# A change to a kernel

A Trainium2 kernel in raw Bass. Each change is traced through the code before it is run; then its result is given, and at the end why.

## The inputs

From the reference program:

~~~python
kernel_name = 'mk_gnn_preln_d1_gnn_r8_0468a0'
_drawn_inputs = setup_inputs
def setup_inputs(seed: int=0):
    np.random.seed(seed)
    _w = jnp.asarray
    def _rec_inputs():
        import jax
        import jax.numpy as jnp
        _gk = jax.random.key(seed)
        x = -0.0003713 + 1 * jax.random.normal(jax.random.fold_in(_gk, 1), (12500, 128), jnp.float32)
        _s = jax.random.randint(jax.random.fold_in(_gk, 2), (100000,), 0, 12500, jnp.int32)
        _d = jax.random.randint(jax.random.fold_in(_gk, 3), (100000,), 0, 12500, jnp.int32)
        _loop = jnp.arange(12500, dtype=jnp.int32)
        src = jnp.concatenate([_s, _d, _loop])
        dst = jnp.concatenate([_d, _s, _loop])
        _o = jnp.argsort(dst, stable=True)
        src = src[_o]
        dst = dst[_o]
        return (x, src, dst)
    x, src, dst = _rec_inputs()
    def _L0_gnn_setup():
        import jax, jax.numpy as jnp
        import numpy as np
        N = 12500
        E = 75000
        D_IN = 128
        D = 128
        L = 3
        def gru_cell(m, h, w_ih, w_hh, b_ih, b_hh):
            gi = m @ w_ih.T + b_ih
            gh = h @ w_hh.T + b_hh
            ir, iz, inn = jnp.split(gi, 3, axis=-1)
            hr, hz, hn = jnp.split(gh, 3, axis=-1)
            r = jax.nn.sigmoid(ir + hr)
            z = jax.nn.sigmoid(iz + hz)
            n = jnp.tanh(inn + r * hn)
            return (1.0 - z) * n + z * h
        key = jax.random.key(seed)
        ks = jax.random.split(key, 10)
        s = 1.0 / np.sqrt(D)
        x = jax.random.normal(ks[0], (N, D_IN), dtype=jnp.float32)
        edge_index = jax.random.randint(ks[1], (2, E), 0, N, dtype=jnp.int64)
        lin_w = jax.random.normal(ks[2], (D, D_IN), dtype=jnp.float32) * (1.0 / np.sqrt(D_IN))
        lin_b = jnp.zeros((D,), dtype=jnp.float32)
        weight = jax.random.normal(ks[3], (L, D, D), dtype=jnp.float32) * s
        w_ih = jax.random.normal(ks[4], (3 * D, D), dtype=jnp.float32) * s
        w_hh = jax.random.normal(ks[5], (3 * D, D), dtype=jnp.float32) * s
        b_ih = jnp.zeros((3 * D,), dtype=jnp.float32)
        b_hh = jnp.zeros((3 * D,), dtype=jnp.float32)
        return {'x': x, 'lin_w': lin_w, 'lin_b': lin_b, 'weight': weight, 'w_ih': w_ih, 'w_hh': w_hh, 'b_ih': b_ih, 'b_hh': b_hh, 'edge_index': edge_index}
    _L0_gnn_all = _L0_gnn_setup()
    _L0_gnn_in = {k: v for k, v in _L0_gnn_all.items() if k in ('lin_w', 'lin_b', 'weight', 'w_ih', 'w_hh', 'b_ih', 'b_hh')}
    del _L0_gnn_all
    return {'x': x, 'src': src, 'dst': dst, 'L0_gnn_lin_w': _L0_gnn_in['lin_w'], 'L0_gnn_lin_b': _L0_gnn_in['lin_b'], 'L0_gnn_weight': _L0_gnn_in['weight'], 'L0_gnn_w_ih': _L0_gnn_in['w_ih'], 'L0_gnn_w_hh': _L0_gnn_in['w_hh'], 'L0_gnn_b_ih': _L0_gnn_in['b_ih'], 'L0_gnn_b_hh': _L0_gnn_in['b_hh']}
def setup_inputs(seed=0):
    import zlib
    import numpy as np
    out = dict(_drawn_inputs(seed))
    spreads = {'L0_gnn_lin_b': (0.0, 0.1), 'L0_gnn_b_ih': (0.0, 0.1), 'L0_gnn_b_hh': (0.0, 0.1)}
    factors = {}
    for name, (base, spread) in spreads.items():
        noise = np.random.default_rng([zlib.crc32(name.encode()), seed]).standard_normal(out[name].shape)
        drawn = base * np.exp(spread * noise) if base else spread * noise
        out[name] = jnp.asarray(drawn.astype(out[name].dtype))
    for name, factor in factors.items():
        out[name] = (out[name] * factor).astype(out[name].dtype)
    return out
~~~

## The kernel

This version passes the check below. Parts that the changes do not touch are left out, as marked.

~~~python
from contextlib import ExitStack
import concourse.bass as bass
from concourse import mybir
P = 128
LAYERS = 3
EPS = 1e-5
TN = 256
TB = TN // P
QC = 4
QE = QC * P
W = 36
SQ = 26
DQ = 12
GQ = SQ - DQ
HB = 7
SLW = 256
RW = 2 * HB * W
# ... lines 18 to 30 stand in the diff
BUILD_SPARE = 2
MARGIN = 2.5
# ... lines 33 to 36 left out
PTN = 512
PTB = PTN // P
PRO = 5
ALU = mybir.AluOpType
ACT = mybir.ActivationFunctionType
AX_X = mybir.AxisListType.X
F32 = mybir.dt.float32
# ... lines 44 to 56 stand in the diff
    NB = NODES // P
    ROUNDS = NB // (2 * HB)
    SLICES = 2 * ROUNDS
    PASSES = NPAD // (PTN * PRO)
    NQ = src.shape[1] // QC
    NSB = NQ // SQ
    AGG = NODES + W
    assert NPAD % (PTN * PRO) == 0 and NQ % SQ == 0 and out.shape[0] % TN == 0 and NB % (2 * HB) == 0
    assert NPAD >= NODES and NT <= P and NQ <= 512 and PASSES >= 2
    GSB = GQ // 2
    G_STEPS = NSB * GSB
    KD = int(NSB * FIRST_DENSE)
    KG = NSB - KD
    TURN = KG * SQ // 2
    STEPS = [TURN + KD * GSB, G_STEPS, G_STEPS]
# ... lines 72 to 75 left out
    PARTS = NB // (2 * HB)
    BUILD_ORDER = list(range(KG, NSB)) + list(range(KG))
    DENSE_OF = [list(range(KG, NSB)), list(range(NSB)), list(range(NSB))]
    DENSE0 = [0, KD, KD + NSB]
    DENSE_FROM = [TURN, 0, 0]
    def quads_of(layer, s):
# ... lines 82 to 84 left out
        first = SQ * (DENSE_OF[layer][0] + i // GSB) + DQ + 2 * (i % GSB)
# ... lines 86 to 89 left out
    def quads_by(s):
        done = rounds_by(s)
        return 0 if done == 0 else min((done - 1) // ROUNDS + 2, BUILDS)
    def blocks_by(layer, s):
        count = len(DENSE_OF[layer]) * NB
        steps = STEPS[layer] - DENSE_FROM[layer] - EARLY[layer]
# ... lines 96 to 101 stand in the diff
        quads = min(NQ, int(bound(t)) + 1)
        last = quads - 1
        k, offset = last // SQ, last % SQ
        i = k - DENSE_OF[layer][0]
        if i < 0:
            return last // 2
        begun = DENSE_FROM[layer] + i * GSB
# ... lines 109 to 123 left out
    def dense_done(layer, s):
        done = sum(1 for i in range(len(DENSE_OF[layer])) if superblock_step(layer, i) < s)
        return DQ * (DENSE0[layer] + done)
    with ExitStack() as ctx:
        def sb(name, shape, dt=F32):
            return ctx.enter_context(nc.sbuf_tensor(name, shape, dt))
# ... lines 130 to 139 stand in the diff
        pc = sb("pieces_out", [P, TB, MW], BF16)
        edge_src = sb("edge_src", [P, NQ * QC], I32)
        edge_rel = sb("edge_rel", [P, NQ * QC])
        wih = sb("wih", [P, 3 * P])
        whh = sb("whh", [P, 3 * P])
        wmsg = sb("wmsg", [P, (LAYERS - 1) * P])
        ident = sb("ident", [P, P])
        onehot = sb("onehot", [P, 3, 2 * QC, W], BF16)
# ... lines 148 to 154 left out
        psum = ctx.enter_context(nc.psum_tensor("psum", [P, 8, PTN], F32))
# ... lines 156 to 165 left out
        def f32_at(reg, byte, n):
            return reg[:, byte // 4:byte // 4 + n]
        def i32_at(reg, byte, n):
            return reg[:, byte // 4:byte // 4 + n].bitcast(I32)
        def half_at(reg, byte, n, dt):
            return reg[:, byte // 4:byte // 4 + n // 2].bitcast(dt)
# ... lines 172 to 233 stand in the diff
        rstd = sb("rstd", [P, PRO * PTB])
        s_w = sem("weights_loaded")
# ... lines 236 to 238 left out
        s_iota = sem("iotas_made")
# ... lines 240 to 249 left out
        s_agg0 = sem("aggT_zero")
        s_xl = [sem(f"x_loaded_{i}") for i in range(PASSES)]
# ... lines 252 to 260 left out
        s_m0 = sem("first_messages_ready")
        s_p10 = sem("first_messages_top_piece")
# ... lines 263 to 268 stand in the diff
        s_rows = [sem(f"rows_gathered_{r}") for r in range(RING)]
        s_started = sem("steps_started")
# ... lines 271 to 286 left out
        s_p1 = sem("top_piece_ready")
        s_left = sem("messages_left_psum")
# ... lines 289 to 294 stand in the diff
        s_pad = sem("count_buffers_padded")
# ... lines 296 to 300 left out
        s_ast = [sem(f"counts_stored_{b}") for b in range(EVSLOTS)]
# ... lines 302 to 307 stand in the diff
        s_xX = sem("extra_onehots_ready")
# ... lines 309 to 315 left out
        MSG = psum[:, 3, 0:TN]
        def window(n, q):
            return psum[:, 4 + n % 2, q * W:(q + 1) * W]
        def tile_rows(dram, row0, n=TN):
            return dram[row0:row0 + n, :].rearrange("(b p) d -> p b d", p=P)
        def blocks(ap):
            return ap.rearrange("p (b d) -> p b d", d=P)
        def staggered(*stages, between=None):
            for step in range(PRO + len(stages) - 1):
                if step == PRO and between:
                    between()
                for k, stage in enumerate(stages):
                    if 0 <= step - k < PRO:
                        stage(step - k)
        def prologue_scratch_free(engine):
# ... lines 331 to 336 stand in the diff
        block = ctx.enter_context(nc.Block())
        @block.sync
        def _(sp):
            for i in range(PASSES):
                sp.dma_start(blocks(xp[:, i * PRO * PTN:(i + 1) * PRO * PTN]), tile_rows(x, i * PRO * PTN, PRO * PTN)
                             ).then_inc(s_xl[i], 16)
                if i == 0:
                    sp.dma_start(lin, lin_wT).then_inc(s_w, 16)
                    sp.dma_start(bias[:, 6:7], lin_b).then_inc(s_w, 16)
                    sp.dma_start(wmsg0, weight[0]).then_inc(s_w, 16)
                    for k in range(1, LAYERS):
                        sp.dma_start(wmsg[:, (k - 1) * P:k * P], weight[k]).then_inc(s_w, 16)
                    sp.dma_start(wih[:], w_ihT).then_inc(s_w, 16)
                    sp.dma_start(whh[:], w_hhT).then_inc(s_w, 16)
                    sp.dma_start(bias[:, 0:3], b_ih).then_inc(s_w, 16)
                    sp.dma_start(bias[:, 3:6], b_hh).then_inc(s_w, 16)
            sp.dma_start(dst_i, dst).then_inc(s_dstl, 16)
            sp.dma_start(edge_src[:], src).then_inc(s_src, 16)
            for i in range(PASSES):
                def h0_out(s):
                    t = i * PRO + s
                    sp.wait_ge(s_h0, t + 1)
# ... lines 359 to 388 stand in the diff
                sp.dma_start(counts[BUILD_ORDER[j // DQ], 2 * i:2 * i + 2, :, j % DQ, :].rearrange("s p w -> p s w"),
# ... lines 390 to 412 stand in the diff
            nc.gpsimd.memset(ident[:], 0.0).then_inc(s_const, 1)
            pool.wait_ge(s_const, 1)
            nc.gpsimd.affine_select(out=ident[:], in_=ident[:], compare_op=ALU.not_equal, fill=1.0, base=0,
                                    pattern=[[-1, P]], channel_multiplier=1).then_inc(s_const, 1)
            nc.gpsimd.iota(iota_i, [[1, RW]], base=0, channel_multiplier=0).then_inc(s_const, 1)
# ... lines 418 to 424 stand in the diff
                nc.gpsimd.tensor_copy(pc0[:, s, :, P:2 * P], blocks(r10[:, b, :])).then_inc(s_p20, 1)
                pool.wait_ge(s_p20, t + 1)
                nc.gpsimd.tensor_tensor(pc0[:, s, :, 2 * P:3 * P], blocks(r10[:, b, :]), pc0[:, s, :, P:2 * P],
                                        ALU.subtract).then_inc(s_p30, 1)
            pool.wait_ge(s_ext, 2)
            nc.gpsimd.partition_all_reduce(allext.rearrange("p k g -> p (k g)"),
                                           extremes.rearrange("p k g -> p (k g)"), P, RMAX).then_inc(s_allext, 1)
            prologue_scratch_free(pool)
            pool.wait_ge(s_src, 16)
            for layer in range(LAYERS):
                if layer:
                    pool.wait_ge(s_mst, 16 * NT * layer)
# ... lines 437 to 452 left out
        def _(act):
            act.wait_ge(s_const, 6)
            act.wait_ge(s_w, 16 * (7 + LAYERS - 1))
# ... lines 456 to 459 left out
            for i in range(PASSES):
                def relu_of(s):
                    act.wait_ge(s_xT, i * PRO + s + 1)
                    nc.scalar.activation(u[:, s, :], psum[:, s % 2, :], ACT.Relu).then_inc(s_u, 1)
                def h0_of(s):
# ... lines 465 to 467 left out
                    nc.scalar.activation(h0[:, s, :], psum[:, 2 + s % 2, :], ACT.Identity, bias=bias[:, 6:7]
                                         ).then_inc(s_h0, 1)
                def top_of(s):
                    act.wait_ge(s_m0, i * PRO + s + 1)
# ... lines 472 to 481 stand in the diff
                    act.wait_ge(s_h, g - STATES + 1)
                if layer:
                    act.wait_ge(s_hst, 16 * (g - NT + 1))
                act.dma_start(hbuf[g % STATES], states[:, t * TN:(t + 1) * TN]).then_inc(s_hl[g % STATES], 16)
# ... lines 486 to 494 left out
            def candidate(layer, t):
# ... lines 496 to 498 left out
                if layer < LAYERS - 1:
                    nc.scalar.activation(blocks(aggT[:, t * TN:(t + 1) * TN]),
                                         ident[:].unsqueeze(1).to_broadcast([P, TB, P]), ACT.Copy, scale=0.0
# ... lines 502 to 507 stand in the diff
                if layer == LAYERS - 1:
                    return
# ... lines 510 to 517 stand in the diff
                    act.wait_ge(s_left, g + 1)
                    nc.scalar.copy(pc[:, :, P:2 * P], blocks(r1)).then_inc(s_p2, 1)
            def store(layer, t):
                g = layer * NT + t
                if layer < LAYERS - 1:
                    act.wait_ge(s_p3, g + 1)
                    act.dma_start(tile_rows(messages[layer + 1], t * TN), pc[:]).then_inc(s_mst, 16)
# ... lines 525 to 538 stand in the diff
                    store(layer, tiles_at[s - LOW_LAG[layer]])
            def evacuate(r):
                act.wait_ge(s_bld, r + 1)
                if r >= EVSLOTS:
                    act.wait_ge(s_ast[r % EVSLOTS], 16 * (r // EVSLOTS))
                nc.scalar.copy(ev[r % EVSLOTS][:, :, 0:HB * W],
                               psum[:, COUNT_BANKS[r % 3], 0:RW].rearrange("p (s w) -> p s w", w=HB * W)).then_inc(s_ev, 1)
# ... lines 546 to 549 left out
            act.wait_ge(s_pad, EVSLOTS)
# ... lines 551 to 567 left out
            act.wait_ge(s_outst, 16 * NT)
        @block.tensor
        def _(pe):
            pe.wait_ge(s_w, 16 * (7 + LAYERS - 1))
            pe.wait_ge(s_const, 2)
            for i in range(PASSES):
# ... lines 574 to 578 left out
                def transposes(s):
                    pe.wait_ge(s_xn, i * PRO + s + 1)
                    bank_read(s_u, s)
                    for b in range(PTB):
                        mm = nc.tensor.transpose(psum[:, s % 2, b * P:(b + 1) * P], xn[:, s, b * P:(b + 1) * P],
# ... lines 584 to 590 left out
                def messages_of(s):
# ... lines 592 to 596 left out
                    for b in range(PTB):
                        mm = nc.tensor.matmul(psum[:, 4 + s % 4, b * P:(b + 1) * P], h0[:, s, b * P:(b + 1) * P],
                                              wmsg0, start=True, stop=True)
# ... lines 600 to 603 left out
            for c in range(QC):
                mm = nc.tensor.matmul(psum[0:1, 0, 0:NQ], small[:, 16:17], outside.rearrange(
# ... lines 606 to 614 left out
            def next_messages(layer, t):
# ... lines 616 to 618 left out
                for b in range(TB):
                    cols = slice(b * P, (b + 1) * P)
                    if layer == LAYERS - 1:
                        mm = nc.tensor.transpose(MSG[:, cols], hnew[:, cols], ident[:])
                    else:
                        mm = nc.tensor.matmul(MSG[:, cols], hnew[:, cols], wmsg[:, layer * P:(layer + 1) * P],
                                              start=True, stop=True)
                mm.then_inc(s_m, 1)
# ... lines 627 to 644 left out
            def sum_chunk(n, i):
                h, c = i // QC, i % QC
                for k in range(PIECES):
                    mm = nc.tensor.matmul(window(n, h), rows[:, n % RING, i, k * P:(k + 1) * P],
                                          onehot[:, n % 3, i, :], start=(c == 0 and k == 0),
# ... lines 650 to 657 stand in the diff
                if r == 0:
# ... lines 659 to 662 left out
                for k, c in enumerate(SUBORDER):
                    n = 2 * HB * SUBW[c]
                    x_round = xs[j % 2][c][:, n * i:n * (i + 1)].rearrange("p (b w) -> p b w", w=SUBW[c])
                    mm = nc.tensor.matmul(by_block[:, :, SUBLOW[c]:SUBLOW[c] + SUBW[c]], blocks_oh[j % 2][:, c, :],
                                          x_round, start=(k == 0), stop=True, skip_group_check=(k > 0))
                mm.then_inc(s_bld, 1)
            def dense_block(layer, d):
                k, b = d // NB, d % NB
# ... lines 671 to 679 stand in the diff
                    pe.wait_ge(s_ev, BUILD_ROUNDS)
# ... lines 681 to 690 stand in the diff
                    mm.then_inc(s_dense, 1)
# ... lines 692 to 694 left out
            pe.sem_inc(s_xd, 1)
# ... lines 696 to 702 stand in the diff
                            with pe.Fori(0, windows):
                                for i in range(ROUNDS):
                                    pe.reg_add(rounds_done, rounds_done, 1)
                                    pe.wait_ge(s_xX, pe.snap(rounds_done))
                                    for c in range(QC):
                                        mm = nc.tensor.matmul(psum[:, 6, 0:RW], xlo[:, c, :], xx[:, c, :],
                                                              start=(c == 0), stop=(c == QC - 1))
# ... lines 710 to 721 stand in the diff
            pe.wait_ge(s_flags, 1)
# ... lines 723 to 750 left out
        def _(dve):
# ... lines 752 to 757 stand in the diff
                                        ALU.subtract).then_inc(s_r10, 1)
            for i in range(PASSES):
# ... lines 760 to 788 left out
            nc.vector.tensor_copy(edge_rel[:], dst_i).then_inc(s_dst, 1)
# ... lines 790 to 834 left out
            nc.vector.tensor_scalar(tile_bound, tile_bound, NQ / NODES, MARGIN, ALU.mult, ALU.add).then_inc(s_plan, 1)
            dve.wait_ge(s_plan, 9 + QC)
            nc.vector.tensor_tensor(needed[0:NT, :], needed[0:NT, :], tile_bound[0:NT, :], ALU.is_gt).then_inc(s_late, 1)
# ... lines 838 to 846 left out
            nc.vector.tensor_reduce(small[0:1, 12:13], lowest[0:1, :], AX_X, ALU.max).then_inc(s_plan, 1)
            dve.wait_ge(s_laterow, 16)
            nc.vector.tensor_reduce(small[0:1, 13:14], plan[0:1, 1, 0:NT].bitcast(F32), AX_X, ALU.max).then_inc(s_plan, 1)
# ... lines 850 to 852 left out
            nc.vector.tensor_copy(plan[:, 1, :], lowest[0:1, :]).then_inc(s_plan, 1)
# ... lines 854 to 859 left out
            nc.vector.tensor_scalar(per_superblock(split_i), dense_src, P - 1, None, ALU.bitwise_and).then_inc(s_keys, 1)
            dve.wait_ge(s_keys, 1)
            nc.vector.tensor_copy(los, split_i).then_inc(s_keys, 1)
# ... lines 863 to 866 left out
            def chunk_of(ap, c, quads):
                return ap.rearrange("p (s q c) -> p s q c", q=quads, c=QC)[:, :, 0:DQ, c]
            for c in range(QC):
# ... lines 870 to 876 stand in the diff
            rounds_done = dve.alloc_register("extra_rounds_dve")
# ... lines 878 to 884 left out
            def extra_windows(layer):
# ... lines 886 to 891 stand in the diff
                            low = dve.value_load(plan[0:1, 0, bass.ds(q, 1)], min_val=0, max_val=NODES - 1)
                            dve.reg_mov(extra_low, low)
# ... lines 894 to 907 left out
                            with dve.Fori(0, windows):
# ... lines 909 to 915 left out
                                for i in range(ROUNDS):
# ... lines 917 to 923 left out
                                    nc.vector.tensor_copy(xcount, psum[:, 6, 0:RW]).then_inc(s_xA, 1)
                                dve.reg_add(all_rounds, rounds_done, 1)
                                dve.wait_ge(s_xd, dve.snap(all_rounds))
                                cols = aggT[:, bass.ds(dve.snap(extra_low, min_val=0, max_val=NODES), W)]
# ... lines 928 to 947 left out
            def add_step(layer, s, n):
                first = quads_of(layer, s)[0]
# ... lines 950 to 957 left out
                if s == 0 and layer:
                    dve.wait_ge(s_zero, NT * layer)
                if dense_done(layer, s):
                    dve.wait_ge(s_dadd, dense_done(layer, s))
                for h, q in enumerate(quads_of(layer, s)):
                    cols = aggT[:, bass.ds(lows[q], W)]
                    if n or h:
                        dve.wait_ge(s_add, 2 * n + h)
                    nc.vector.tensor_tensor(cols, cols, window(n, h), ALU.add).then_inc(s_add, 1)
            def add_superblock(layer, i, s):
                kg, k = DENSE0[layer] + i, DENSE_OF[layer][i]
                dve.wait_ge(s_dsum, kg + 1)
                dve.wait_ge(s_add, added(layer, s + 1))
                for half in range(2):
                    count = DQ // 2
                    values = lows_of(SQ * k + half * count, count)
                    for j in range(count):
                        q = half * count + j
                        cols = aggT[:, bass.ds(values[j], W)]
                        if kg or q:
                            dve.wait_ge(s_dadd, DQ * kg + q)
                        nc.vector.tensor_tensor(cols, cols, psum[:, 6 + kg % 2, q * W:(q + 1) * W], ALU.add
                                                ).then_inc(s_dadd, 1)
            def first_rest(layer, t):
# ... lines 982 to 987 stand in the diff
                    dve.wait_ge(s_xres, 16 * (t + 1))
                    if t:
                        dve.wait_ge(s_outst, 16 * t)
                    nc.vector.tensor_tensor(mst, MSG, xres, ALU.add).then_inc(s_left, 1)
# ... lines 992 to 1006 left out
            def blend_state(layer, g):
                dve.wait_ge(s_n, g + 1)
                nc.vector.tensor_tensor(blend, hbuf[g % STATES], gn, ALU.subtract).then_inc(s_blend, 1)
# ... lines 1010 to 1013 left out
                if g:
                    dve.wait_ge(s_m, g)
                    dve.wait_ge(s_hst, 16 * min(g, NT * (LAYERS - 1)))
# ... lines 1017 to 1019 left out
            def block_onehot(j):
                if j >= 2:
                    dve.wait_ge(s_bld, ROUNDS * (j - 1))
# ... lines 1023 to 1027 left out
            def quad_onehot(j):
                block_onehot(j)
                for c in range(QC):
                    col = quad_column(j) + c
                    made = nc.vector.tensor_scalar(xs[j % 2][c], iota_x[:, 0:NB * SUBW[c]], keys[:, col:col + 1],
# ... lines 1033 to 1039 stand in the diff
                    nc.vector.tensor_scalar(iota_x[:, k * RW:k * RW + wide_by], iota_hi[:, 0:wide_by],
                                            float(k * RW), None, ALU.add).then_inc(s_xiota, 1)
                for b in range(EVSLOTS):
                    nc.vector.memset(ev[b], 0.0).then_inc(s_pad, 1)
                dve.wait_ge(s_xiota, -(-XIOTA // RW))
# ... lines 1045 to 1048 left out
            def tile_phases(layer, tiles_at, s):
                if s - 1 in tiles_at:
                    blend_state(layer, layer * NT + tiles_at[s - 1])
                if s - 3 in tiles_at and LOW_LAG[layer] == 3:
                    low_piece(layer, tiles_at[s - 3])
                if s - 2 in tiles_at:
# ... lines 1055 to 1063 stand in the diff
                        counting_buffers()
                    if s < STEPS[layer] and n + 2 < TOTAL:
                        later = layer if s + 2 < STEPS[layer] else layer + 1
                        make_onehot(later, n + 2 - STEP0[later], n + 2)
                    tile_phases(layer, tiles_at, s)
                    if layer == 0 and s < STEPS[0]:
                        for j in range(quads_by(s), quads_by(s + 1)):
                            quad_onehot(j)
                    for i in range(len(DENSE_OF[layer])):
                        if superblock_step(layer, i) == s:
# ... lines 1074 to 1079 stand in the diff
                    dve.sem_inc(s_xdone, 1)
                with dve.If(late < 1):
# ... lines 1082 to 1086 left out
def kernel(x, src, dst, L0_gnn_lin_w, L0_gnn_lin_b, L0_gnn_weight, L0_gnn_w_ih, L0_gnn_w_hh, L0_gnn_b_ih,
# ... lines 1088 to 1092 left out
    N, D = x.shape
    E = src.shape[0]
    nodes_unit = 2 * HB * P
    tiles = -(-N // nodes_unit) * nodes_unit
    whole = -(-tiles // (PTN * PRO)) * PTN * PRO
# ... lines 1098 to 1101 left out
    def by_quad(a, pad):
        whole = np.full(edges, pad, np.int32)
# ... lines 1104 to 1107 left out
    arrays = {
# ... lines 1109 to 1112 left out
        "lin_b": columns(L0_gnn_lin_b),
        "weight": np.ascontiguousarray(L0_gnn_weight),
        "w_ihT": np.ascontiguousarray(np.asarray(L0_gnn_w_ih).T),
        "w_hhT": np.ascontiguousarray(np.asarray(L0_gnn_w_hh).T),
# ... lines 1117 to 1127 stand in the diff
    gated_graph_layers(nc, **args)
    r = run_bass_kernel_spmd(nc, [{f"in_{n}": a for n, a in arrays.items()}], core_ids=[0])
    return r.results[0]["out_rows"][:N]
~~~

## The check

Each version is built for the chip and then run in the instruction-level simulator with its race detector on. The run must end, and the outputs must be finite and agree with the reference within bounds. A version can fail by a data race, a semaphore race, a deadlock, NaN or inf, wrong values, a read of memory that it has not written, or a refusal by the build. The simulator fills memory that was never written with NaN and refuses most reads of bytes that still belong to an earlier tile.

## Change 1, to the kernel above

~~~diff
--- before.py
+++ after.py
@@ -18,13 +18,14 @@
 RING = 4
 PIECES = 3
 MW = PIECES * P
-ABUF = 4
+ABUF = 3
+UBUF = 2
+HALVES = 2
 SUBLOW = (0, 0, 11, 19)
 SUBW = (12, 19, 17, 17)
 SUBORDER = (1, 3, 0, 2)
 EVSLOTS = 8
 COUNT_BANKS = (6, 7, 1)
-HELD = 4
 EARLY = (2, 4, 4)
 FIRST_DENSE = 3 / 8
 BUILD_FROM = 6
@@ -44,13 +45,15 @@
 I32 = mybir.dt.int32
 BF16 = mybir.dt.bfloat16
 F16 = mybir.dt.float16
+F32R = mybir.dt.float32r
 DVE_E = mybir.EngineType.DVE
 RMAX = bass.bass_isa.ReduceOp.max
 FAR = 1 << 20
 FARKEY = 1.0e5
 OUTSIDE = 65536.0
 ON_CHIP = "the plan is made on the chip from node numbers below the number of rows"
-def gated_graph_layers(nc, x, src, dst, lin_wT, lin_b, weight, w_ihT, w_hhT, b_ih, b_hh, out, messages, states, counts):
+def gated_graph_layers(nc, x, src, dst, lin_wT, lin_b, weight, w_ihT, w_hhT, b_ih, b_hh, out, messages, plain, states,
+                       counts):
     NPAD = x.shape[0]
     NT = out.shape[0] // TN
     NODES = NT * TN
@@ -96,6 +99,28 @@
         return min(max(s - DENSE_FROM[layer], 0) * count // steps, count)
     def superblock_step(layer, i):
         return next(s for s in range(STEPS[layer]) if blocks_by(layer, s + 1) >= (i + 1) * NB)
+    def last_step(v):
+        used, j = v // SLICES, v % SLICES
+        layer = max(l for l in range(LAYERS) if DENSE0[l] <= used)
+        d = (used - DENSE0[layer]) * NB + (j + 1) * HB - 1
+        return layer, next(s for s in range(STEPS[layer]) if blocks_by(layer, s + 1) > d)
+    def first_step(v):
+        used, j = v // SLICES, v % SLICES
+        layer = max(l for l in range(LAYERS) if DENSE0[l] <= used)
+        d = (used - DENSE0[layer]) * NB + j * HB
+        return layer, next(s for s in range(STEPS[layer]) if blocks_by(layer, s + 1) > d)
+    def slices_made_at():
+        head, tail = {}, {}
+        for v in range((DENSE0[-1] + NSB) * SLICES):
+            layer, begun = first_step(v)
+            if v < UBUF or last_step(v - UBUF)[0] < layer:
+                head.setdefault((layer, DENSE_FROM[layer]), []).append(v)
+            elif last_step(v - UBUF)[1] == begun:
+                tail.setdefault((layer, begun), []).append(v)
+            else:
+                head.setdefault((layer, last_step(v - UBUF)[1] + 1), []).append(v)
+        return head, tail
+    SLICES_AT_HEAD, SLICES_AT_TAIL = slices_made_at()
     def bound(t):
         return NQ / NODES * TN * (t + 1) + MARGIN
     def ready_after(layer, t):
@@ -130,10 +155,14 @@
         def sem(name):
             return ctx.enter_context(nc.semaphore(name))
         aggT = sb("aggT", [P, AGG])
-        PB = max(NB * MW * 2, NPAD * 4 + 2 * PRO * PTN * 4 + 8 * P + 4 * RW)
-        region = sb("pieces_region", [P, PB // 4])
-        SBYTES = ABUF * DQ * SLW * 2
-        stage_r = sb("stage_region", [P, SBYTES // 4])
+        ST0 = NB * P * 4
+        XP = NPAD * 4
+        DI = NQ * QC * 4
+        DI0 = XP + 8 * P
+        PB = max(ST0 + ABUF * DQ * SLW * 2, DI0 + DI + 16 * NQ + 4 * RW + 4 * NQ)
+        region = sb("messages_region", [P, PB // 4])
+        wide_counts = sb("wide_counts", [P, UBUF, DQ, HB * W], F32R)
+        halves = sb("message_halves", [P, UBUF, HB, HALVES * P], F32R)
         ring_r = sb("ring_region", [P, RING * 8 * MW // 2])
         temps = sb("temps", [P, 10 * TN])
         third = sb("third_state_tile", [P, TN])
@@ -172,62 +201,61 @@
         hbuf = [temps[:, b * TN:(b + 1) * TN] for b in range(2)] + [third[:]]
         gr, gz, gn, npre, blend, hnew, r1, xres = (temps[:, (2 + b) * TN:(3 + b) * TN] for b in range(8))
         mst = r1
-        res = half_at(region, 0, NB * MW, BF16).rearrange("p (b d) -> p b d", d=MW)
+        res = f32_at(region, 0, NB * P).rearrange("p (b d) -> p b d", d=P)
         first_two = [(SUBLOW[c], SUBLOW[c] + SUBW[c]) for c in SUBORDER[:2]]
         XIOTA = NB * max(SUBW)
         assert first_two[0][0] == 0 and first_two[0][1] == first_two[1][0] and first_two[1][1] == W and XIOTA <= 2048
         AB = DQ * SLW * 2
-        stage = [half_at(stage_r, b * AB, DQ * SLW, F16).rearrange("p (q w) -> p q w", w=SLW) for b in range(ABUF)]
+        stage = [half_at(region, ST0 + b * AB, DQ * SLW, F16).rearrange("p (q w) -> p q w", w=SLW)
+                 for b in range(ABUF)]
         rows = half_at(ring_r, 0, RING * 8 * MW, BF16).rearrange("p (r c d) -> p r c d", c=8, d=MW)
-        XP = NPAD * 4
         xp = f32_at(region, 0, NPAD)
-        xn = f32_at(region, XP, PRO * PTN).rearrange("p (s n) -> p s n", n=PTN)
-        u = f32_at(region, XP + PRO * PTN * 4, PRO * PTN).rearrange("p (s n) -> p s n", n=PTN)
-        PREST = XP + 2 * PRO * PTN * 4
-        lin = f32_at(region, PREST, P)
-        wmsg0 = f32_at(region, PREST + 4 * P, P)
-        iota_i = i32_at(region, PREST + 8 * P, RW)
-        assert PREST + 8 * P + 4 * RW <= PB
+        lin = f32_at(region, XP, P)
+        wmsg0 = f32_at(region, XP + 4 * P, P)
+        m0 = aggT[:, 0:PRO * PTN].rearrange("p (s n) -> p s n", n=PTN)
+        xn = aggT[:, PRO * PTN:2 * PRO * PTN].rearrange("p (s n) -> p s n", n=PTN)
+        u = aggT[:, 2 * PRO * PTN:3 * PRO * PTN].rearrange("p (s n) -> p s n", n=PTN)
+        BORROWED = 3 * PRO * PTN
+        assert BORROWED <= AGG and BORROWED % P == 0
         h0 = temps[:, 0:PRO * PTN].rearrange("p (s n) -> p s n", n=PTN)
         pc0 = half_at(ring_r, 0, PRO * PTB * MW, BF16).rearrange("p (s b d) -> p s b d", b=PTB, d=MW)
         R10 = PRO * PTB * MW * 2
         r10 = f32_at(ring_r, R10, 4 * PTN).rearrange("p (s n) -> p s n", n=PTN)
         assert R10 + 4 * PTN * 4 <= RING * 8 * MW * 2
-        DI = NQ * QC * 4
-        dst_i = i32_at(stage_r, 0, NQ * QC)
-        real_dst = f32_at(stage_r, 0, NQ * QC)
-        extremes = f32_at(stage_r, DI, 2 * NQ).rearrange("p (k g) -> p k g", k=2)
-        allext = f32_at(stage_r, DI + 8 * NQ, 2 * NQ).rearrange("p (k g) -> p k g", k=2)
-        lowest = f32_at(stage_r, DI + 16 * NQ, NQ)
-        needs = f32_at(stage_r, DI + 20 * NQ, NQ)
-        group_i = i32_at(stage_r, DI + 24 * NQ, NQ)
-        group_f = f32_at(stage_r, DI + 28 * NQ, NQ)
-        PL = DI + 32 * NQ
+        dst_i = i32_at(region, DI0, NQ * QC)
+        real_dst = f32_at(region, DI0, NQ * QC)
+        EX0 = DI0 + DI
+        extremes = f32_at(region, EX0, 2 * NQ).rearrange("p (k g) -> p k g", k=2)
+        allext = f32_at(region, EX0 + 8 * NQ, 2 * NQ).rearrange("p (k g) -> p k g", k=2)
+        iota_i = i32_at(region, EX0 + 16 * NQ, RW)
+        group_f = f32_at(region, EX0 + 16 * NQ + 4 * RW, NQ)
+        lowest = f32_at(region, ST0, NQ)
+        needs = allext[:, 0, :]
+        group_i = onehot[:].rearrange("p a b c -> p (a b c)")[:, 0:2 * NQ].bitcast(I32)
         DC = BUILDS * QC
-        assert 8 * DC <= DI
-        keys = f32_at(stage_r, 0, DC)
-        los = f32_at(stage_r, 4 * DC, DC)
-        split_i = i32_at(stage_r, PL, DC)
-        blocks_oh = [half_at(stage_r, DI + b * QC * P * 2, QC * P, BF16
+        assert 8 * DC <= DI and 4 * DC <= 8 * NQ and ST0 + 4 * NQ <= DI0 and 4 * NQ <= 3 * 2 * QC * W * 2
+        keys = f32_at(region, DI0, DC)
+        los = f32_at(region, DI0 + 4 * DC, DC)
+        split_i = i32_at(region, EX0, DC)
+        XB = NB * sum(SUBW) * 2
+        xs = [[half_at(region, b * XB + NB * sum(SUBW[:c]) * 2, NB * SUBW[c], BF16)
+               for c in range(QC)] for b in range(2)]
+        iota_x = half_at(region, 2 * XB, XIOTA, F16)
+        LO0 = 2 * XB + 2 * XIOTA
+        blocks_oh = [half_at(region, LO0 + b * QC * P * 2, QC * P, BF16
                              ).rearrange("p (c w) -> p c w", w=P) for b in range(2)]
-        assert PL + 4 * DC <= SBYTES
-        XS0 = HELD * 2 * HB * MW * 2
-        XB = NB * sum(SUBW) * 2
-        xs = [[half_at(region, XS0 + b * XB + NB * sum(SUBW[:c]) * 2, NB * SUBW[c], BF16)
-               for c in range(QC)] for b in range(2)]
-        iota_x = half_at(region, XS0 + 2 * XB, XIOTA, F16)
-        assert XS0 + 2 * XB + 2 * XIOTA <= NB * MW * 2
-        EV0 = DI + 2 * QC * P * 2
-        ev = [half_at(stage_r, EV0 + b * 2 * SLW * 2, 2 * SLW, F16).rearrange("p (s w) -> p s w", w=SLW)
+        EV0 = LO0 + 2 * QC * P * 2
+        ev = [half_at(region, EV0 + b * 2 * SLW * 2, 2 * SLW, F16).rearrange("p (s w) -> p s w", w=SLW)
               for b in range(EVSLOTS)]
-        assert EV0 + EVSLOTS * 2 * SLW * 2 <= SBYTES
+        assert EV0 + EVSLOTS * 2 * SLW * 2 <= ST0
         outside = real_dst
         span = needs[0:1, :]
         span_i = group_i[0:1, :]
         xx = half_at(temps, 2 * TN * 4, QC * RW, BF16).rearrange("p (c w) -> p c w", w=RW)
         xlo = half_at(temps, 2 * TN * 4 + QC * RW * 2, QC * P, BF16).rearrange("p (c w) -> p c w", w=P)
         assert QC * RW * 2 + QC * P * 2 <= 5 * TN * 4
-        xcount = half_at(temps, 8 * TN * 4, RW, F16)
+        xcount = f32_at(temps, 8 * TN * 4, RW)
+        m32 = xres
         bn = sb("bn", [P, PRO * PTB, 6])
         meanvar = sb("meanvar", [P, PRO * PTB, 2])
         std = sb("std", [P, PRO * PTB])
@@ -263,6 +291,8 @@
         s_r10 = sem("first_messages_rest")
         s_p20 = sem("first_messages_middle_piece")
         s_p30 = sem("first_messages_low_piece")
+        s_p320 = sem("first_messages_whole")
+        s_plain0 = [sem(f"first_whole_messages_stored_{s}") for s in range(PRO)]
         s_h0T = [sem(f"h0_stored_{s}") for s in range(PRO)]
         s_m0st = [sem(f"first_messages_stored_{s}") for s in range(PRO)]
         s_brz = sem("bias_rz_ready")
@@ -289,6 +319,8 @@
         s_p2 = sem("middle_piece_ready")
         s_p3 = sem("low_piece_ready")
         s_mst = sem("messages_stored")
+        s_m32 = sem("messages_whole_ready")
+        s_plain = sem("whole_messages_stored")
         s_xres = sem("residual_loaded")
         s_outst = sem("out_stored")
         s_res = [sem(f"pieces_loaded_{i}") for i in range(PARTS)]
@@ -302,6 +334,9 @@
         s_al = [sem(f"counts_loaded_{b}") for b in range(ABUF)]
         s_dense = sem("count_slices_used")
         s_dsum = sem("superblock_summed")
+        s_wide = sem("count_slices_widened")
+        s_high = sem("high_halves_ready")
+        s_low = sem("low_halves_ready")
         s_dadd = sem("superblock_sums_added")
         s_xrel = sem("extra_key_steps")
         s_xquad = sem("extra_quads_prepared")
@@ -331,6 +366,15 @@
             for s in range(PRO):
                 engine.wait_ge(s_h0T[s], 16 * PASSES)
                 engine.wait_ge(s_m0st[s], 16 * PASSES)
+                engine.wait_ge(s_plain0[s], 16 * PASSES)
+        def slice_used(engine, v):
+            if v < 0:
+                return
+            k, j = v // SLICES, v % SLICES
+            if j == SLICES - 1:
+                engine.wait_ge(s_dsum, k + 1)
+            else:
+                engine.wait_ge(s_dense, k * (SLICES - 1) + j + 1)
         def each_step(layer):
             for s in range(STEPS[layer]):
                 yield s, STEP0[layer] + s
@@ -359,30 +403,25 @@
                     sp.dma_start(states[:, t * PTN:(t + 1) * PTN], h0[:, s, :]).then_inc(s_h0T[s], 16)
                 def m0_out(s):
                     t = i * PRO + s
+                    sp.wait_ge(s_p320, t + 1)
+                    sp.dma_start(tile_rows(plain[0], t * PTN, PTN), blocks(m0[:, s, :])).then_inc(s_plain0[s], 16)
                     sp.wait_ge(s_p30, t + 1)
                     sp.dma_start(tile_rows(messages[0], t * PTN, PTN), pc0[:, s]).then_inc(s_m0st[s], 16)
                 staggered(h0_out, m0_out)
             sp.wait_ge(s_late, 1)
             sp.dma_start(plan[0:1, 1, 0:NT], needed[0:NT, :].bitcast(I32)).then_inc(s_laterow, 16)
-            def pieces_in(layer, i):
+            def messages_in(layer, i):
                 sp.dma_start(res[:, 2 * HB * i:2 * HB * (i + 1), :],
-                             tile_rows(messages[layer], 2 * HB * P * i, 2 * HB * P)).then_inc(s_res[i], 16)
-            def slice_used(v):
-                if v < 0:
-                    return
-                k, j = v // SLICES, v % SLICES
-                if j == SLICES - 1:
-                    sp.wait_ge(s_dsum, k + 1)
-                else:
-                    sp.wait_ge(s_dense, k * (SLICES - 1) + j + 1)
+                             tile_rows(plain[layer], 2 * HB * P * i, 2 * HB * P)).then_inc(s_res[i], 16)
             def counts_in(v):
                 used, j = v // SLICES, v % SLICES
                 k = DENSE_OF[0][used] if used < KD else (used - KD) % NSB
+                if v >= ABUF:
+                    sp.wait_ge(s_wide, v - ABUF + 1)
                 sp.dma_start(stage[v % ABUF], counts[k, j]).then_inc(s_al[v % ABUF], 16)
             prologue_scratch_free(sp)
-            sp.wait_ge(s_iota, 3)
             for i in range(PARTS):
-                pieces_in(0, i)
+                messages_in(0, i)
             for r in range(BUILD_ROUNDS):
                 j, i = r // ROUNDS, r % ROUNDS
                 sp.wait_ge(s_ev, r + 1)
@@ -390,23 +429,20 @@
                              ev[r % EVSLOTS]).then_inc(s_ast[r % EVSLOTS], 16)
             for b in range(EVSLOTS):
                 sp.wait_ge(s_ast[b], 16 * len(range(b, BUILD_ROUNDS, EVSLOTS)))
+            messages_in(0, 0)
             for v in range(KD * SLICES):
-                if v == ABUF:
-                    for i in range(HELD, PARTS):
-                        pieces_in(0, i)
-                slice_used(v - ABUF)
+                if 1 <= v < PARTS:
+                    messages_in(0, v)
                 counts_in(v)
             for layer in range(1, LAYERS):
                 first = DENSE0[layer] * SLICES
+                for v in range(ABUF):
+                    counts_in(first + v)
                 for i in range(PARTS):
-                    for v in range(max(0, 2 * i - SLICES + ABUF), max(0, 2 * i + 2 - SLICES + ABUF)):
-                        slice_used(first + v - ABUF)
-                        counts_in(first + v)
-                    slice_used(first - SLICES + 2 * i + 1)
-                    sp.wait_ge(s_mst, 16 * ((layer - 1) * NT + min(NT, 2 * HB * P * (i + 1) // TN)))
-                    pieces_in(layer, i)
+                    sp.wait_ge(s_low, first - SLICES + 2 * i + 2)
+                    sp.wait_ge(s_plain, 16 * ((layer - 1) * NT + min(NT, 2 * HB * P * (i + 1) // TN)))
+                    messages_in(layer, i)
                 for v in range(ABUF, NSB * SLICES):
-                    slice_used(first + v - ABUF)
                     counts_in(first + v)
         @block.gpsimd
         def _(pool):
@@ -418,7 +454,7 @@
             nc.gpsimd.iota(group_i, [[1, NQ]], base=1, channel_multiplier=0).then_inc(s_const, 1)
             nc.gpsimd.iota(xhi_i[:, 0:1], [[0, 1]], base=TN, channel_multiplier=TN).then_inc(s_const, 1)
             nc.gpsimd.memset(eps, EPS).then_inc(s_const, 1)
-            nc.gpsimd.memset(aggT[:], 0.0).then_inc(s_agg0, 1)
+            nc.gpsimd.memset(aggT[:, BORROWED:AGG], 0.0).then_inc(s_agg0, 1)
             for t in range(PASSES * PRO):
                 s, b = t % PRO, t % PRO % 4
                 pool.wait_ge(s_r10, t + 1)
@@ -472,10 +508,16 @@
                     if i:
                         act.wait_ge(s_m0st[s], 16 * i)
                     nc.scalar.copy(pc0[:, s, :, 0:P], blocks(psum[:, 4 + s % 4, :])).then_inc(s_p10, 1)
+                    if i:
+                        act.wait_ge(s_plain0[s], 16 * i)
+                    nc.scalar.copy(m0[:, s, :], psum[:, 4 + s % 4, :]).then_inc(s_p320, 1)
                 staggered(relu_of, h0_of, top_of, between=(lambda: std_of(i + 1)) if i + 1 < PASSES else None)
             act.wait_ge(s_brz, 1)
-            act.wait_ge(s_agg0, 1)
             prologue_scratch_free(act)
+            nc.scalar.activation(blocks(aggT[:, 0:BORROWED]),
+                                 ident[:].unsqueeze(1).to_broadcast([P, BORROWED // P, P]), ACT.Copy, scale=0.0
+                                 ).then_inc(s_agg0, 1)
+            act.wait_ge(s_agg0, 2)
             def state_tile_in(g):
                 layer, t = g // NT, g % NT
                 if g >= STATES:
@@ -502,6 +544,7 @@
                                          ).then_inc(s_zero, 1)
                 else:
                     act.wait_ge(s_left, g)
+                    act.wait_ge(s_plain, 16 * NT * (LAYERS - 1))
                     act.dma_start(blocks(xres), tile_rows(x, t * TN)).then_inc(s_xres, 16)
             def top_piece(layer, t):
                 g = layer * NT + t
@@ -510,8 +553,12 @@
                 act.wait_ge(s_h, g + 1)
                 act.dma_start(states[:, t * TN:(t + 1) * TN], hnew).then_inc(s_hst, 16)
                 act.wait_ge(s_m, g + 1)
+                act.wait_ge(s_plain, 16 * g)
+                nc.scalar.copy(m32, MSG).then_inc(s_m32, 1)
                 act.wait_ge(s_mst, 16 * g)
                 nc.scalar.copy(pc[:, :, 0:P], blocks(MSG)).then_inc(s_p1, 1)
+                act.wait_ge(s_m32, g + 1)
+                act.dma_start(tile_rows(plain[layer + 1], t * TN), blocks(m32)).then_inc(s_plain, 16)
             def middle_piece(layer, t):
                 g = layer * NT + t
                 if layer < LAYERS - 1:
@@ -525,14 +572,22 @@
                 else:
                     act.wait_ge(s_left, g + 1)
                     act.dma_start(tile_rows(out, t * TN), blocks(mst)).then_inc(s_outst, 16)
+            def widen(v):
+                act.wait_ge(s_al[v % ABUF], 16 * (v // ABUF + 1))
+                slice_used(act, v - UBUF)
+                nc.scalar.copy(wide_counts[:, v % UBUF, :, :], stage[v % ABUF][:, :, 0:HB * W]).then_inc(s_wide, 1)
             def step_begin(layer, tiles_at, s):
                 if s - 1 in tiles_at:
                     candidate(layer, tiles_at[s - 1])
+                for v in SLICES_AT_HEAD.get((layer, s), ()):
+                    widen(v)
                 if s - 2 in tiles_at:
                     top_piece(layer, tiles_at[s - 2])
                 if s in tiles_at:
                     gates(layer, tiles_at[s])
             def step_end(layer, tiles_at, s):
+                for v in SLICES_AT_TAIL.get((layer, s), ()):
+                    widen(v)
                 if s - 2 in tiles_at:
                     middle_piece(layer, tiles_at[s - 2])
                 if s - LOW_LAG[layer] in tiles_at:
@@ -650,8 +705,6 @@
                                           stop=(c == QC - 1 and k == PIECES - 1))
                 if i == 2 * QC - 1:
                     mm.then_inc(s_sum, 1)
-            def pieces_loaded(layer, i):
-                pe.wait_ge(s_res[i], 16 * (layer + 1 + (i >= HELD)))
             def count_round(r):
                 j, i = r // ROUNDS, r % ROUNDS
                 pe.wait_ge(s_x, j + 1)
@@ -671,9 +724,8 @@
                 kg = DENSE0[layer] + k
                 v = kg * SLICES + b // HB
                 if b % HB == 0:
-                    pe.wait_ge(s_al[v % ABUF], 16 * (v // ABUF + 1))
-                if k == 0 and b % (2 * HB) == 0:
-                    pieces_loaded(layer, b // (2 * HB))
+                    pe.wait_ge(s_wide, v + 1)
+                    pe.wait_ge(s_low, v + 1)
                 if d == 0:
                     pe.wait_ge(s_xdone, layer + 1)
                 if kg == 0 and b == 0:
@@ -681,10 +733,11 @@
                 if b == 0 and kg >= 2:
                     pe.wait_ge(s_dadd, DQ * (kg - 1))
                 cols = slice((b % HB) * W, (b % HB + 1) * W)
-                for piece in range(PIECES):
-                    mm = nc.tensor.matmul(psum[:, 6 + kg % 2, 0:DQ * W], res[:, b, piece * P:(piece + 1) * P],
-                                          stage[v % ABUF][:, :, cols], start=(b == 0 and piece == 0),
-                                          stop=(b == NB - 1 and piece == PIECES - 1))
+                for half in range(HALVES):
+                    mm = nc.tensor.matmul(psum[:, 6 + kg % 2, 0:DQ * W],
+                                          halves[:, v % UBUF, b % HB, half * P:(half + 1) * P],
+                                          wide_counts[:, v % UBUF, :, cols], start=(b == 0 and half == 0),
+                                          stop=(b == NB - 1 and half == HALVES - 1))
                 if b == NB - 1:
                     mm.then_inc(s_dsum, 1)
                 elif b % HB == HB - 1:
@@ -696,7 +749,7 @@
             def extra_windows(layer):
                 with pe.If(wide > 0):
                     for i in range(PARTS):
-                        pe.wait_ge(s_res[i], 16 * (layer + 1 + (layer > 0 and i >= HELD)))
+                        pe.wait_ge(s_res[i], 16 * (layer + 2 if layer else 1))
                     with pe.Fori(0, NQ) as q:
                         windows = pe.value_load(plan[0:1, 1, bass.ds(q, 1)], min_val=0, max_val=NODES // XW + 2)
                         with pe.If(windows > 0):
@@ -710,12 +763,9 @@
                                     mm.then_inc(s_xA0, 1)
                                     pe.wait_ge(s_xA, pe.snap(rounds_done))
                                     for b in range(2 * HB):
-                                        for piece in range(PIECES):
-                                            mm = nc.tensor.matmul(
-                                                psum[:, 7, 0:W], res[:, 2 * HB * i + b, piece * P:(piece + 1) * P],
-                                                xcount[:, b * W:(b + 1) * W],
-                                                start=(i == 0 and b == 0 and piece == 0),
-                                                stop=(i == ROUNDS - 1 and b == 2 * HB - 1 and piece == PIECES - 1))
+                                        mm = nc.tensor.matmul(
+                                            psum[:, 7, 0:W], res[:, 2 * HB * i + b, :], xcount[:, b * W:(b + 1) * W],
+                                            start=(i == 0 and b == 0), stop=(i == ROUNDS - 1 and b == 2 * HB - 1))
                                     mm.then_inc(s_xd, 1)
                         pe.end_ifs()
                 pe.end_ifs()
@@ -752,6 +802,7 @@
             def rest_of(t):
                 s = t % PRO
                 dve.wait_ge(s_p10, t + 1)
+                dve.wait_ge(s_p320, t + 1)
                 if t >= 4:
                     dve.wait_ge(s_p30, t - 3 if s == 4 else (t // PRO) * PRO)
                 nc.vector.tensor_tensor(blocks(r10[:, s % 4, :]), blocks(psum[:, 4 + s % 4, :]), pc0[:, s, :, 0:P],
@@ -870,7 +921,7 @@
                 nc.vector.scalar_tensor_tensor(chunk_of(keys, c, DQ), chunk_of(split_i, c, DQ), float(SUBW[c]),
                                                chunk_of(edge_rel[:], c, SQ), ALU.mult, ALU.add).then_inc(s_keys, 1)
             dve.wait_ge(s_keys, 3 + QC)
-            dve.wait_ge(s_agg0, 1)
+            dve.wait_ge(s_agg0, 2)
             prologue_scratch_free(dve)
             wide = flag_value(DVE_E, 0)
             late = flag_value(DVE_E, 1)
@@ -886,6 +937,7 @@
                 with dve.If(wide > 0):
                     if layer:
                         dve.wait_ge(s_zero, NT * layer)
+                        dve.wait_ge(s_plain, 16 * NT * layer)
                     with dve.Fori(0, NQ) as q:
                         windows = dve.value_load(plan[0:1, 1, bass.ds(q, 1)], min_val=0, max_val=NODES // XW + 2)
                         with dve.If(windows > 0):
@@ -982,6 +1034,7 @@
                 g = layer * NT + t
                 if layer < LAYERS - 1:
                     dve.wait_ge(s_p1, g + 1)
+                    dve.wait_ge(s_m32, g + 1)
                     nc.vector.tensor_tensor(blocks(r1), blocks(MSG), pc[:, :, 0:P], ALU.subtract).then_inc(s_left, 1)
                 else:
                     dve.wait_ge(s_m, g + 1)
@@ -1033,7 +1086,7 @@
                                                    -float(SUBLOW[c]), ALU.subtract, ALU.is_equal)
                 made.then_inc(s_x, 1)
             def counting_buffers():
-                for i in range(HELD, PARTS):
+                for i in range(PARTS):
                     dve.wait_ge(s_res[i], 16)
                 for k in range(-(-XIOTA // RW)):
                     wide_by = min(RW, XIOTA - k * RW)
@@ -1055,9 +1108,21 @@
                     first_rest(layer, tiles_at[s - 2])
                 if s - 2 in tiles_at and LOW_LAG[layer] == 2:
                     low_piece(layer, tiles_at[s - 2])
+            def split(layer, v):
+                used, j = v // SLICES, v % SLICES
+                if used == DENSE0[layer] and j % 2 == 0:
+                    dve.wait_ge(s_res[j // 2], 16 * (layer + 2))
+                slice_used(dve, v - UBUF)
+                whole = res[:, HB * j:HB * (j + 1), :]
+                high, low = (halves[:, v % UBUF, :, half * P:(half + 1) * P] for half in range(HALVES))
+                nc.vector.tensor_copy(high, whole).then_inc(s_high, 1)
+                dve.wait_ge(s_high, v + 1)
+                nc.vector.tensor_tensor(low, whole, high.bitcast(F32), ALU.subtract).then_inc(s_low, 1)
             def layer_steps(layer, tiles_at):
                 for s in all_steps(layer, tiles_at):
                     n = STEP0[layer] + s
+                    for v in SLICES_AT_HEAD.get((layer, s), ()):
+                        split(layer, v)
                     if s < STEPS[layer]:
                         add_step(layer, s, n)
                     if layer == 0 and s == BUILD_FROM - 1:
@@ -1074,6 +1139,8 @@
                             add_superblock(layer, i, s)
                     if s in tiles_at:
                         gate_n(layer * NT + tiles_at[s])
+                    for v in SLICES_AT_TAIL.get((layer, s), ()):
+                        split(layer, v)
             for layer in range(LAYERS):
                 if layer:
                     extra_windows(layer)
@@ -1117,11 +1184,13 @@
         "b_ih": columns(L0_gnn_b_ih),
         "b_hh": columns(L0_gnn_b_hh),
     }
-    nc = bacc.Bacc("TRN2", target_bir_lowering=False, num_devices=1)
+    nc = bacc.Bacc("TRN2", target_bir_lowering=False, num_devices=1, dynamic_dma_scratch_size=8192)
     args = {n: nc.dram_tensor(f"in_{n}", a.shape, mybir.dt.from_np(a.dtype), kind="ExternalInput").ap()
             for n, a in arrays.items()}
     args["messages"] = [nc.dram_tensor(f"messages_{i}", (tiles if i else whole, MW), BF16, kind="Internal").ap()
                         for i in range(LAYERS)]
+    args["plain"] = [nc.dram_tensor(f"plain_{i}", (tiles if i else whole, D), F32, kind="Internal").ap()
+                     for i in range(LAYERS)]
     args["states"] = nc.dram_tensor("states", (P, whole), F32, kind="Internal").ap()
     args["counts"] = nc.dram_tensor("counts", (edges // unit, tiles // (HB * P), P, DQ, SLW), F16, kind="Internal").ap()
     args["out"] = nc.dram_tensor("out_rows", (tiles, D), F32, kind="ExternalOutput").ap()
~~~

### Trace

1. Hunks in order.
   - Constants: `ABUF = 3`, `UBUF = 2`, `HALVES = 2`; `HELD` goes.
   - `F32R` and a `plain` DRAM list are added.
   - `last_step`, `first_step` and `slices_made_at` give each count slice a step, at its head or tail.
   - Region layout: `res` becomes fp32, `stage` moves into `region`, `wide_counts` and `halves` are new, and `m0`, `xn`, `u` borrow `aggT`.
   - Semaphores: `s_p320`, `s_plain0`, `s_m32`, `s_plain`, `s_wide`, `s_high`, `s_low`.
   - SP: `messages_in` reads `plain`, and `counts_in` waits on `s_wide`.
   - Pool and ACT share the zeroing of `aggT`.
   - ACT: `m32` copy and store, and `widen`.
   - PE: dense matmuls use `halves` × `wide_counts`, waiting `s_wide` and `s_low`.
   - DVE: `split` at heads and tails; `counting_buffers` waits for all parts.
   - Build: DMA scratch is 8192.

2. Sizes. 12500 rows round to `tiles` = 12544 and `whole` = 12800, so NT = 49, NB = 98, ROUNDS = 7, SLICES = 14, PARTS = 7. There are 212500 edges; rounded up to superblocks of 26·512 = 13312 they give NSB = 16 and NQ = 416 (the rounding line is left out). KD = 6, KG = 10, GSB = 7, TURN = 130, STEPS = [172, 112, 112].

3. Space. ST0 = 50176 and the stage end is 50176 + 18432 = 68608. The other arm is 52224 + 6656 + 6656 + 2016 + 1664 = 69216, so PB = 69216. The new total is 69216 + 24192 + 14336 = 107744. The old one was 75264 + 24576 = 99840. Growth is 7904 bytes. The Trainium skill's SBUF page puts the DMA-descriptor scratch at 16 KiB per partition; cutting it to 8192 returns 8192, which covers the growth with 288 bytes over.

4. Do the build buffers collide? XB = 98·65·2 = 12740, `iota_x` starts at 25480, LO0 = 29204, EV0 = 31252, and the end is 39444, below 50176. All offsets divide by 4. These bytes alias `res` parts 0 to 5. The first load of `res` precedes them by `dve.wait_ge(s_res[i], 16)` for every part. The reload `messages_in(0, 0)` and its followers come after SP's waits on every `s_ast`, which follow `s_ev`, `s_bld` and the one-hots. Ordered.

5. Do the count stages overwrite live plan data? `stage` covers 50176 to 68608, over `lowest`, `keys`, `los`, `split_i` and `iota_i`. The first `counts_in(0)` sits behind the same `s_ast` waits, and the keys are consumed before the last round is stored. The plan lines that read `needs` as `allext[:, 0, :]` are left out, so that alias cannot be traced.

6. `aggT` borrowing. Pool zeroes columns 7680 to 12580, and ACT zeroes 0 to 7680 only after `prologue_scratch_free(act)`, which now includes `s_plain0`. ACT and DVE wait `s_agg0` at 2. `u` and `xn` are consumed before h0 is stored. That access is closed.

7. `s_res` values: layer 0 loads twice (16, 32), layer 1 reaches 48, layer 2 reaches 64. `split` waits 16·(layer + 2) = 32, 48, 64, which agrees. The reload in a later layer waits `s_low` at first − 14 + 2i + 2, that is, until both slices of part i in the previous layer's last superblock are split.

8. `m32` is `xres`. `top_piece` waits `s_plain` ≥ 16·g before rewriting it, and the last layer's `xres` load waits 16·98. `first_rest` waits `s_p1` as well as `s_m32` before it reads `MSG`, so the two engines do not read that bank together there.

9. Now the schedule of slices. Dense work in layer 0: count = 6·98 = 588, steps = 172 − 130 − 2 = 40. With m = s − 130, `blocks_by(0, s)` = m·588 // 40, about 14.7 blocks a step, slightly over two slices of seven. Two slots exist, so a third slice in a step must be made at the tail. First trip: v = 0 and v = 1 are at the head of step 130. At m = 0 the blocks are 0 to 13; v = 2 begins at block 14, in step 131, after v = 0 ended in step 130, so it goes to the head of 131.

10. Are queue orders monotone? A slice not put at the head of `DENSE_FROM[layer]` goes to the tail of `begun` when `last_step(v - UBUF)` equals it, else to the head of the step after. `last_step` does not decrease with v, so DVE and ACT take slices in rising v, and the count waits `s_wide, v + 1` and `s_low, v + 1` identify them.

11. What sits on DVE between head and tail of one step? The printed order is `add_step`, one-hots, `tile_phases`, `add_superblock(layer, i, s)` where `superblock_step(layer, i) == s`, then `gate_n`, then the tail `split`. `add_superblock` begins with `dve.wait_ge(s_dsum, kg + 1)`. Could the last slice of that superblock be one made at this tail? That needs the end of slice j = 11 (block offset 83) and the superblock's end (offset 97) in one step: 15 blocks ending exactly at a superblock border.

12. Superblock 0 ends at block 97. At m = 6 the step covers 88 to 101, and block 83 lies in m = 5. Slice 13 is at a head; no trouble. Superblock 1 ends at block 195; m = 13 covers 191 to 204, and block 181 is earlier. No trouble.

13. Superblock 2 ends at block 293. `blocks_by(0, 149)` = 19·588 // 40 = 11172 // 40 = 279, and `blocks_by(0, 150)` = 20·588 // 40 = 294. Step 149 covers 279 to 293.
   - v = 41: used 2, j = 13. `first_step(41)`: d = 196 + 91 = 287, step 149.
   - `last_step(39)`: d = 196 + 12·7 − 1 = 279; `blocks_by(0, 149)` = 279 is not above 279, so step 149.
   - They are equal, so v = 41 goes to `SLICES_AT_TAIL[(0, 149)]`.
   - `superblock_step(0, 2)`: the first s with `blocks_by(0, s + 1)` ≥ 294 is 149.

14. In step 149 DVE reaches `add_superblock(0, 2, 149)` and waits `s_dsum` ≥ 3. That increment belongs to PE's block 97 of superblock 2, which is in slice 41. At the first block of the slice PE executes `pe.wait_ge(s_low, v + 1)`, 42. The 42nd `s_low` comes from `split(0, 41)`, which is later in DVE's program. DVE's stream is in order, so neither moves. ACT's `widen(41)` does not help, since PE needs `s_low` too. The PE main loop is left out, but no PE order supplies `s_low` 42.

15. The last trip repeats it: `blocks_by(0, 169)` = 39·588 // 40 = 573 and the next is 588, so superblock 5 has the same pattern.

16. Remaining places. `F32R` operands go into `matmul` at 432 columns, 1728 bytes, within one bank. `split`'s subtract reads `high` only after `s_high`. Neither gives an earlier certain failure.

17. Weighing. The circular wait in step 149 of layer 0 follows from integers and the printed DVE order, and holds on every schedule. The unseen plan aliases are only possibilities. The forecast is a hang: DVE waiting on `s_dsum` 3 and PE on `s_low` 42.

Verdict before the run: it deadlocks (chance of passing: 5 in 100).

### Result

The version deadlocked.

~~~text
DeadlockException: Deadlock detected!
simulate(): machine quiescent with 34 timeline(s) still parked — deadlock:
  core 0 I-19678: parked on SemWait { wait: SyncWait { sync_type: semaphore, id: 209, ant_name: Some("superblock_summed"), wait_mode: sem_ge_imm, wait_value: Some(3), wait_reg: None }, receive_overhead_ns: 8 }
  core 0 I-3035: parked on SemWait { wait: SyncWait { sync_type: semaphore, id: 210, ant_name: Some("count_slices_widened"), wait_mode: sem_ge_imm, wait_value: Some(44), wait_reg: None }, receive_overhead_ns: 0 }
  core 0 I-42507: parked on SemWait { wait: SyncWait { sync_type: semaphore, id: 212, ant_name: Some("low_halves_ready"), wait_mode: sem_ge_imm, wait_value: Some(42), wait_reg: None }, receive_overhead_ns: 29 }
~~~

## Trying a fix

Step 14 found it: I-19678 is `add_superblock` at `superblock_summed` 3, and I-42507 is PE at `low_halves_ready` 42, due from `split(0, 41)`. The repair puts tail splits ahead of `add_superblock`; one reorder also covers step 15.

~~~diff
--- before.py
+++ after.py
@@ -1135,4 +1135,6 @@
                         for j in range(quads_by(s), quads_by(s + 1)):
                             quad_onehot(j)
+                    for v in SLICES_AT_TAIL.get((layer, s), ()):
+                        split(layer, v)
                     for i in range(len(DENSE_OF[layer])):
                         if superblock_step(layer, i) == s:
@@ -1140,6 +1142,4 @@
                     if s in tiles_at:
                         gate_n(layer * NT + tiles_at[s])
-                    for v in SLICES_AT_TAIL.get((layer, s), ()):
-                        split(layer, v)
             for layer in range(LAYERS):
                 if layer:
~~~

The moved `split(0, 41)` waits only for slice 39, whose halves are already made, so PE can finish superblock 2 before DVE waits for it. No count, buffer or semaphore value changes. ACT still widens tail slices in `step_end`, after `gates`; if the left-out PE loop put dense blocks before the gate matmuls, a second cycle could follow. Later layers, races and the plan aliases remain untested, but the printed orders favour a pass. Chance of passing: 77 in 100.

The patched version passed the check.

The pass confirms that the tail splits now come early enough, in the superblock of step 15 too; not run on a chip. It cures the cycle. In a tail step that also has a `gate_n`, `gate_n` now stands behind `split`, so that order is given up. Two wordings are too strong: the message does not say that "I-19678 is `add_superblock`", since ACT's `widen(43)` awaits the same value, and `split` also waits for its own `s_high`.

## Why change 1 failed

The deciding rule comes from the code: one in-order stream waits on a value that its own later instruction enables. The Trainium skill's PSUM page calls the VectorE queue strict FIFO, so a chip would hang too (not run). Before the change the dense matmuls read `stage` and `res`, both filled by DMAs from SP, so the superblock's sum needed no later DVE work of that step.

The trace in hindsight. Steps 13 and 14 decided it, and both hold. Step 15's repeat, for superblock 5, is right by arithmetic but was not reached in the failing run; the moved splits remove it as well. Steps 2, 5 and 14 lean on left-out lines, and say so. The pass of the patched version settles for this check step 5's doubt about `needs`, the space sum of step 3 and the `F32R` operands of step 16.

To carry over. When a change makes an engine produce data for another engine's work late in a step, check with the real schedule numbers that no earlier wait in that same engine's program needs the result of that work, above all where a step ends exactly on a group's border.
